# A change to a kernel

A Trainium2 kernel in raw Bass for eight cores. Each change is traced through the code before it is run; then its result is given, and at the end why.

## The inputs

From the reference program:

~~~python
kernel_name = 'mk_seq_preln_d1_jaxref_2048_523892'
def setup_inputs(seed: int = 0):
    np.random.seed(seed)
    _w = jnp.asarray
    def _L0_attn_setup():
        import jax, jax.numpy as jnp
        import numpy as np
        DIM = 2048
        N_HEAD = 16
        HEAD_DIM = DIM // N_HEAD
        key = jax.random.key(seed)
        k1, k2, k3 = jax.random.split(key, 3)
        B, N = (8, 4096)
        x = jax.random.normal(k1, (B, N, DIM), dtype=jnp.float32)
        w_qkv = jax.random.normal(k2, (3 * DIM, DIM), dtype=jnp.float32) * DIM ** (-0.5)
        w_proj = jax.random.normal(k3, (DIM, DIM), dtype=jnp.float32) * DIM ** (-0.5)
        return {'x': x, 'w_qkv': w_qkv, 'w_proj': w_proj}
    _L0_attn_in = _L0_attn_setup()
    def _L0_ffn_setup():
        import jax, jax.numpy as jnp
        import numpy as np
        LHS_BITS = 8
        RHS_BITS = 8
        def fake_quant(x, bits, axes):
            qmax = 2.0 ** (bits - 1) - 1.0
            amax = jnp.max(jnp.abs(x), axis=axes, keepdims=True)
            scale = jnp.where(amax > 0, amax / qmax, jnp.ones_like(amax))
            q = jnp.clip(jnp.round(x / scale), -qmax, qmax) * scale
            return x + jax.lax.stop_gradient(q - x)
        key = jax.random.key(seed)
        k1, k2, k3 = jax.random.split(key, 3)
        B, S, D, F = (4, 2048, 2048, 2048)
        x = jax.random.normal(k1, (B, S, D), dtype=jnp.float32)
        kernel = jax.random.normal(k2, (D, F), dtype=jnp.float32) * (1.0 / np.sqrt(D))
        bias = jax.random.normal(k3, (F,), dtype=jnp.float32) * 0.02
        return {'x': x, 'kernel': kernel, 'bias': bias}
    _L0_ffn_in = _L0_ffn_setup()
    _d = {
        "L0_attn_x": _L0_attn_in["x"],
        "L0_attn_w_qkv": _L0_attn_in["w_qkv"],
        "L0_attn_w_proj": _L0_attn_in["w_proj"],
        "L0_ffn_kernel": _L0_ffn_in["kernel"],
        "L0_ffn_bias": _L0_ffn_in["bias"],
    }
    _x0 = _d["L0_attn_x"]
    _d["L0_attn_x"] = jax.random.normal(jax.random.fold_in(jax.random.key(seed), 1), (1, 8192, 2048), dtype=_x0.dtype)
    del _x0
    return _d
~~~

## The kernel

This version passes the check below. Parts that the changes do not touch are left out, as marked.

~~~python
import numpy as np
import ml_dtypes
import concourse.bass as bass
import concourse.mybir as mybir
from concourse.bass_utils import run_bass_kernel_spmd
BF = ml_dtypes.bfloat16
F32 = mybir.dt.float32
BF16 = mybir.dt.bfloat16
F16 = mybir.dt.float16
I16 = mybir.dt.int16
I8 = mybir.dt.int8
AF = mybir.ActivationFunctionType
ALU = mybir.AluOpType
AX = mybir.AxisListType
NL, D, H, HD, E = 1024, 2048, 16, 128, 6144
NT, NC, NE, NG = 8, 16, 48, 32
SCALE = float(HD) ** -0.5
EPS = 1e-5
GUARD = 1e-30
Q = 1.0 / 127.0
MAGIC = 12582912.0
NW, NX = 6, 4
HEADE, SE0, NP = 4, 6, 18
TAILE = NE - SE0 - 2 * NP
VT = 6
JOBS = ([(e, 0) for e in range(HEADE)] + [(e, 1) for e in range(HEADE)]
# ... lines 27 to 29 left out
NJ = len(JOBS)
JIDX = {jb: j for j, jb in enumerate(JOBS)}
NH = 2 * SE0
NQ = NJ - TAILE
P0 = TAILE
Y0 = P0 + 32
NS = Y0 + 32
YORD = ([(k, u) for u in range(4) for k in range(2)]
        + [(k, u) for k in range(2, NT) for u in range(4)])
YIDX = {ku: y for y, ku in enumerate(YORD)}
L0, LP = P0 + 5, 6
LASTF = ((0, 2), (2, 3), (3, 4))
LASTC = ((1536, 1792), (1792, 2048), (0, 512), (512, 1024), (1024, 1536))
SLOTB = (0, 1, 5)
def _qbank(j):
    if j >= NQ:
        return SLOTB[(j - NQ) % 3]
    if j >= NH:
        return (j - NH) % 3
    return {8: 5, 9: 1, 10: 3, 11: 2}.get(j, j % 5)
QBANK = [_qbank(j) for j in range(NJ)]
QPREV = [max([i for i in range(j) if QBANK[i] == QBANK[j]], default=None)
         for j in range(NJ)]
def wslot(e):
    if e < NW:
        return e
    if e < NW + NX:
        return e
    return (e - NW - NX) % NW
def wcount(e):
    return 16 * (1 + sum(wslot(i) == wslot(e) for i in range(e)))
PSTEPS = [(0, 0), (5, 1), (9, 2), (15, 3), (19, 4)]
PANEL = {(29 * i + a) // 4: (i, k) for i in range(NC // 2) for a, k in PSTEPS}
SETS = ((0, 1, 2), (4, 3, 5))
ORDER = (1, 5, 6, 2, 7, 3, 4)
def prod(p, m):
    return 7 * p + ORDER.index(m) + 1
def build_program():
    nc = bass.Bass("TRN2", target_bir_lowering=False,
                   dynamic_dma_scratch_size=8192)
    d_xatt = nc.dram_tensor("x_att", [NL, D], F32, kind="ExternalInput").ap()
    d_xres = nc.dram_tensor("x_res", [NL, D], F32, kind="ExternalInput").ap()
    d_wqkv = nc.dram_tensor("wqkv", [128 * NE, D], F32, kind="ExternalInput").ap()
    d_wp = nc.dram_tensor("wp", [512, 8192], F32, kind="ExternalInput").ap()
    d_wk = nc.dram_tensor("wk", [D, D], F32, kind="ExternalInput").ap()
    d_bias = nc.dram_tensor("bias", [1, D], F32, kind="ExternalInput").ap()
    d_ident = nc.dram_tensor("ident", [128, 128], F16, kind="ExternalInput").ap()
    d_idb = nc.dram_tensor("idb", [128, 128], BF16, kind="ExternalInput").ap()
    d_neg = nc.dram_tensor("neg", [128, 128], BF16, kind="ExternalInput").ap()
    d_out = nc.dram_tensor("out", [NL, D], F32, kind="ExternalOutput").ap()
    d_kq = nc.dram_tensor("kq_spill", [512, 8192], I8).ap()
    d_ks = nc.dram_tensor("ks_spill", [1, D], F32).ap()
    d_bq = nc.dram_tensor("bq_spill", [1, D], F32).ap()
    BASE = 8448
    def A(name, shape, dt, offset):
        return nc.alloc_sbuf_tensor_at(name, shape, dt, offset=BASE + offset)
# ... lines 86 to 106 left out
    idb = A("idb", [128, 128], BF16, offset=210944)
    neg = A("neg", [128, 128], BF16, offset=211200)
    cols = A("cols", [128, 312], F32, offset=211456)
    xbuf = [A(f"xbuf{t}", [128, 2048], F32,
              offset=(131072 + 8192 * t) if t < 6 else (65536 + 8192 * (t - 6)))
            for t in range(NT)]
    abuf = [A(f"abuf{i}", [128, 2048], F16, offset=81920 + 4096 * i)
            for i in range(4)]
    wkf = [A(f"wkf{i}", [128, 2048], F32, offset=163840 + 8192 * i)
           for i in range(2)]
    kqr = [A(f"kqr{i}", [128, 2048], I8, offset=212704 + 2048 * i)
           for i in range(2)]
    bw = A("bw", [32, 256], F32, offset=65536)
    kM = A("kM", [128, 256], F32, offset=204800)
    kMT = A("kMT", [128, 256], F32, offset=205824)
    kE = A("kE", [128, 512], F32, offset=204800)
    kRow = A("kRow", [128, 512], F32, offset=206848)
    kSm = A("kSm", [128, 64], F32, offset=211200)
    hst = A("hst", [128, 256], F32, offset=204800)
    sT = qT
    xqT = A("xqT", [128, 16384], BF16, offset=32768)
    yI = A("yI", [128, 16384], I16, offset=32768)
    xr = A("xr", [128, 16384], F32, offset=65536)
    kq = [A(f"kq{u}", [128, 8192], BF16,
            offset=16384 if u == 0 else 131072 + 16384 * (u - 1))
          for u in range(4)]
    V8 = [A(f"V8{i}", [128, 2048], BF16, offset=4096 * i) for i in range(2)]
# ... lines 134 to 139 left out
    def cc(i, n=1):
        return cols[:, i:i + n]
    C_BN = [0, 24]
    C_BN2 = [48, 72]
    C_MV = [96 + 2 * t for t in range(8)]
    C_RS = [112 + t for t in range(8)]
    C_NB = [120 + t for t in range(8)]
    C_KA, C_KS, C_KR = 128, 129, 130
    C_NM = [164, 168]
    C_DEN = [180, 184]
    C_RD = [188, 192]
    C_MV2 = [196 + 2 * t for t in range(8)]
    C_NMU = [212 + t for t in range(8)]
    C_RS2 = [220 + t for t in range(8)]
    C_AM = [228 + t for t in range(8)]
    C_SC = [287 + t for t in range(8)]
    C_RR = [244 + t for t in range(8)]
    C_SX = [252 + t for t in range(8)]
    C_YM = [260, 262]
    C_SY = [268 + t for t in range(8)]
    C_RY = [276 + t for t in range(8)]
    C_EPS = 284
    C_NHALF = 285
    pF = [nc.alloc_psum_tensor(f"pF{i}", [128, 512], F32) for i in range(6)]
    pH = [nc.alloc_psum_tensor(f"pH{i}", [128, 1024], F16) for i in range(2)]
# ... lines 165 to 168 left out
    def S_(name):
        if name not in sems:
            sems[name] = nc.semaphore(name).__enter__()
            cnt[name] = 0
        return sems[name]
    def inc(instr, name, k=1):
        h = S_(name)
        instr.then_inc(h, k)
        cnt[name] += k
        return (name, cnt[name])
    def wt(eng, handle):
        eng.wait_ge(S_(handle[0]), handle[1])
    def xr_half(b, h):
        c0 = 8192 * h + 1024 * b
        return xr[:, c0:c0 + 1024]
    def xr_quarter(b, u):
        c0 = 8192 * (u // 2) + 1024 * b + 512 * (u % 2)
        return xr[:, c0:c0 + 512]
    def xr_cols(b, c0, c1):
        o = 8192 * (c0 // 1024) + 1024 * b + c0 % 1024
        return xr[:, o:o + c1 - c0]
    def xr_tile(b):
        return xr.rearrange("p (h b c) -> p b h c", h=2, b=8)[:, b, :, :]
    def y_int(k):
        return yI[:, 2048 * k:2048 * (k + 1)]
    def halves(tile):
        return tile.rearrange("p (h c) -> p h c", h=2)
    def qkv_dst(e, h):
        T = (qT, kT, vT)[e // 16]
        return T.rearrange("p (x i t) -> p i x t", x=512, i=16, t=2)[
            :, e % 16, 256 * h:256 * h + 256, :]
    def qkv_src(j):
        return pF[QBANK[j]][:, :].rearrange("p (x t) -> p x t", x=256, t=2)
    def at_dst(t, hb):
        n0 = 128 * (t % 4)
        return aT.rearrange("p (h c n) -> p h c n", h=2, c=NC)[
            :, t // 4, 8 * hb:8 * hb + 8, n0:n0 + 128]
    def piece_dst(t, i):
        n0 = 128 * (t % 4) + 32 * i
        return aT.rearrange("p (h c n) -> p h c n", h=2, c=NC)[:, 1, :, n0:n0 + 32]
    def piece_cols(t):
        c0 = 96 + 32 * (t - VT)
        m2 = hst[:, c0:c0 + 8].rearrange("p (i k) -> p i k", i=4)
        return c0, m2, hst[:, c0 + 8:c0 + 12], hst[:, c0 + 12:c0 + 16]
    def pair_cols(p):
        return SE0 + 2 * p, SE0 + 2 * p + 1
    def pair_scale(p):
        return SCALE if SE0 + 2 * p < 16 else 1.0
    def bank_src(i):
        return pF[i][:, :].rearrange("p (x t) -> p x t", x=256, t=2)
    def part_src(p):
        return part[p % 2].rearrange("p (x t) -> p x t", x=256, t=2)
    def w_half(p, i, h):
        return wqb[wslot(pair_cols(p)[i])][:, 1024 * h:1024 * (h + 1)]
    def wait_pair_loaded(eng, p):
        for e in pair_cols(p):
            eng.wait_ge(S_(f"wL{wslot(e)}"), wcount(e))
    def wait_job_evac(eng, j):
        if j % 2 == 0:
            eng.wait_ge(S_("qEvV"), j // 2 + 1)
        else:
            eng.wait_ge(S_("qEvS"), j // 2 + 1)
    with nc.Block() as blk:
        @blk.sync
        def _(sync):
            for t in range(NT):
                inc(sync.dma_start(xbuf[t][:, :],
                                   d_xatt[128 * t:128 * (t + 1), :]),
                    f"xL{t}", 16)
                if t == 0:
                    inc(sync.dma_start(ident[:, :], d_ident[:, :]), "cL", 16)
            sync.wait_ge(S_("qMM"), 8)
            inc(sync.dma_start(idb[:, :], d_idb[:, :]), "cI", 16)
            inc(sync.dma_start(wkf[0][:, :], d_wk[0:128, :]), "kL0", 16)
            inc(sync.dma_start(wkf[1][:, :], d_wk[128:256, :]), "kL1", 16)
            inc(sync.dma_start(bw[:, 0:64],
                               d_bias.rearrange("o (p c) -> (o p) c", p=32)),
                "bL", 16)
            for ft in range(NC):
                if ft == 3:
                    sync.wait_ge(S_("bQ"), 1)
                    inc(sync.dma_start(
                        d_bq.rearrange("o (p c) -> (o p) c", p=32), bw[:, 0:64]),
                        "bSt", 16)
                sync.wait_ge(S_("kQ"), ft + 1)
                if ft == NC - 2:
                    inc(sync.dma_start(neg[:, :], d_neg[:, :]), "cN", 16)
                if ft + 2 < NC:
                    inc(sync.dma_start(
                        wkf[ft % 2][:, :],
                        d_wk[128 * (ft + 2):128 * (ft + 3), :]),
                        f"kL{ft % 2}", 16)
                u, f4 = ft // 4, ft % 4
                inc(sync.dma_start(
                    d_kq[128 * u:128 * (u + 1), 2048 * f4:2048 * (f4 + 1)],
                    kqr[ft % 2][:, :]), f"kSp{ft % 2}", 16)
                if ft % 2 == 1:
                    inc(sync.dma_start(d_ks[:, 128 * (ft - 1):128 * (ft + 1)],
                                       kRow[0:1, 0:256]), "kRs", 16)
            def out_store(k):
                sync.wait_ge(S_("yR"), k + 1)
                if k == NT - 2:
                    sync.wait_ge(S_("yRg"), 1)
                inc(sync.dma_start(
                    d_out[128 * k:128 * (k + 1), :].rearrange(
                        "p (h c) -> p h c", h=2), xr_tile(k)), "oS", 16)
            sync.wait_ge(S_("tO"), NG)
            sync.wait_ge(S_("bSt"), 16)
            inc(sync.dma_start(bqb[:, :], d_bq.partition_broadcast(128)),
                "bqL", 16)
            sync.wait_ge(S_("kRs"), 8 * NC)
            inc(sync.dma_start(ksb[:, :], d_ks.partition_broadcast(128)),
                "ksL", 16)
            for k in range(NT - 1):
                out_store(k)
            k = NT - 1
            for i, (c0, c1) in enumerate(LASTC):
                sync.wait_ge(S_("yRq"), i + 1)
                inc(sync.dma_start(
                    d_out[128 * k:128 * (k + 1), c0:c1],
                    xr_cols(k, c0, c1)), "oS", 16)
            sync.wait_ge(S_("oS"), 16 * (NT + 4))
        @blk.gpsimd
        def _(g):
            def wq_load(e):
                inc(g.dma_start(wqb[wslot(e)][:, :],
                                d_wqkv[128 * e:128 * (e + 1), :]),
                    f"wL{wslot(e)}", 16)
            def wp_load(u, i):
                inc(g.dma_start(wpq[u][:, 2048 * i:2048 * (i + 1)],
                                d_wp[128 * u:128 * (u + 1),
                                     2048 * i:2048 * (i + 1)]),
                    f"wpL{u}", 16)
            def rstd(t):
                g.wait_ge(S_("aVar"), t + 1)
                h = inc(g.tensor_tensor(cc(C_RS[t]), cc(C_MV[t] + 1), cc(C_NHALF),
                                        ALU.pow), "aRs")
                if t < 4:
                    wt(g, h)
                    g.wait_ge(S_("aMu"), t + 1)
                    inc(g.tensor_tensor(cc(C_NB[t]), cc(C_NB[t]), cc(C_RS[t]),
                                        ALU.mult), "aRs")
            def rstd4(t):
                g.wait_ge(S_("aVar"), t + 1)
                _, m2, rs, nb = piece_cols(t)
                h = inc(g.tensor_tensor(rs, m2[:, :, 1],
                                        cc(C_NHALF).broadcast_to([128, 4]),
                                        ALU.pow), "aRs4")
                wt(g, h)
                inc(g.tensor_tensor(nb, m2[:, :, 0], rs, ALU.mult), "aRs4")
            def kq_load(u):
                if u == 0:
                    g.wait_ge(S_("kSp0"), 128)
                    g.wait_ge(S_("kSp1"), 128)
                    g.wait_ge(S_("qMM"), NJ)
                else:
                    g.wait_ge(S_("pMM"), 28 + u)
                inc(g.dma_start(kq[u][:, :], d_kq[128 * u:128 * (u + 1), :],
                                max_dma_last_dim=2048), f"kqL{u}", 16)
            g.wait_ge(S_("vNh"), 1)
            rstd(0)
            for e in range(NW):
                if e < 5:
                    g.wait_ge(S_(f"xL{e + 1}"), 16)
                wq_load(e)
                if e < 5:
# ... lines 335 to 340 left out
            for e in range(2):
                g.wait_ge(S_("qMM"), JIDX[(e, 1)] + 1)
                wq_load(e + NW + NX)
            for e in range(2, NW):
                g.wait_ge(S_("qMM"), JIDX[(e, 1)] + 1)
                wq_load(e + NW + NX)
            for p in range(2, NP):
                e = NW + NX + NW + 2 * (p - 2)
                if e < NE:
                    g.wait_ge(S_("sMM"), prod(p, 4))
                    wq_load(e)
                    wq_load(e + 1)
            g.wait_ge(S_("sMM"), prod(NP - 1, 5))
            wp_load(0, 0)
            wp_load(0, 1)
            g.wait_ge(S_("sMM"), prod(NP - 1, 6))
            wp_load(0, 2)
            wp_load(0, 3)
            g.wait_ge(S_("sMM"), prod(NP - 1, 4))
            for i in range(4):
                wp_load(1, i)
            g.wait_ge(S_("kQ"), NC - 1)
            wp_load(2, 0)
            wp_load(2, 1)
            g.wait_ge(S_("kQ"), NC)
            wp_load(2, 2)
            wp_load(2, 3)
            def norm(n):
                g.wait_ge(S_("vRc"), n + 1)
                e3 = Ebuf[n % 2].rearrange("p (j n) -> p j n", j=4)
                rb = cc(C_RD[n % 2], 4).unsqueeze(2).broadcast_to([128, 4, 128])
                inc(g.tensor_tensor(e3, e3, rb, ALU.mult), "gNm")
            for n in range(NG):
                norm(n)
                if n < 4:
                    g.wait_ge(S_("qMM"), JIDX[(NE - TAILE + n, 1)] + 1)
                    wp_load(3, n)
                if n == 16:
                    kq_load(0)
# ... lines 380 to 396 left out
        def _(s):
            def norm(t):
                s.wait_ge(S_("aRs"), 2 * t + 2)
                inc(s.activation(abuf[t % 4][:, :], xbuf[t][:, :], AF.Identity,
                                 bias=cc(C_NB[t]), scale=cc(C_RS[t])), "aN")
            def norm4(t):
                s.wait_ge(S_("aRs4"), 2 * (t - VT) + 2)
                s.wait_ge(S_("aT"), 2 * (t - 3))
                _, _, rs, nb = piece_cols(t)
                for i in range(4):
                    cs = slice(512 * i, 512 * (i + 1))
                    inc(s.activation(abuf[t % 4][:, cs], xbuf[t][:, cs], AF.Identity,
                                     bias=nb[:, i:i + 1], scale=rs[:, i:i + 1]), "aN4")
            def at_evac(t):
                s.wait_ge(S_("aT"), 2 * t + 2)
                src = pH[1][:, :].rearrange("p (c n) -> p c n", c=8)
                inc(s.copy(at_dst(t, 1), src), "aEvS")
            def q_evac(j):
                e, h = JOBS[j]
                s.wait_ge(S_("qMM"), j + 1)
                if e < 16:
                    inc(s.activation(qkv_dst(e, h), qkv_src(j), AF.Copy,
                                     scale=SCALE), "qEvS" if j % 2 else "qEvV")
                else:
                    inc(s.copy(qkv_dst(e, h), qkv_src(j)), "qEvS")
            def u_seed(p):
                b1, b2, _ = SETS[p % 2]
                s.wait_ge(S_("sMM"), prod(p, 1))
                if p >= 2:
                    s.wait_ge(S_("sC12"), p - 1)
                else:
                    wait_job_evac(s, (9, 10)[p])
                inc(s.copy(pF[b2][:, :], pF[b1][:, :]), "sU1")
            def m5_part(p):
                s.wait_ge(S_("sMM"), prod(p, 5))
                inc(s.activation(part[p % 2][:, :], pB[p % 2], AF.Copy,
                                 scale=pair_scale(p)), "sP5")
            def u2_seed(p):
                _, b2, b3 = SETS[p % 2]
                s.wait_ge(S_("sMM"), prod(p, 6))
                if p < 2:
                    wait_job_evac(s, (11, 8)[p])
                inc(s.copy(pF[b3][:, :], pF[b2][:, :]), "sU2")
            def c11(p):
                e1, _ = pair_cols(p)
                if e1 == 16:
                    s.wait_ge(S_("bSt"), 16)
                s.wait_ge(S_("sMM"), prod(p, 2))
                inc(s.activation(qkv_dst(e1, 0), bank_src(SETS[p % 2][0]), AF.Copy,
                                 scale=pair_scale(p)), "sC11")
            def u3_part(p):
                s.wait_ge(S_("sMM"), prod(p, 7))
                if p >= 1:
                    s.wait_ge(S_("sC22"), p)
                inc(s.activation(part2[:, :], pF[SETS[p % 2][2]][:, :], AF.Copy,
                                 scale=pair_scale(p)), "sU3")
            def c21(p):
                _, e2 = pair_cols(p)
                s.wait_ge(S_("sMM"), prod(p, 4))
                inc(s.activation(qkv_dst(e2, 0), bank_src(SETS[p % 2][2]), AF.Copy,
                                 scale=pair_scale(p)), "sC21")
            def exps(g):
                s.wait_ge(S_("vMx"), g + 1)
                if g >= 2:
                    s.wait_ge(S_("vTr"), g - 1)
                for j in range(4):
                    cs = slice(128 * j, 128 * (j + 1))
                    i = s.activation(Ebuf[g % 2][:, cs], pF[3 + g % 2][:, cs],
                                     AF.Exp, bias=cc(C_NM[g % 2] + j),
                                     accum_out=cc(C_DEN[g % 2] + j))
                inc(i, "sEx")
            def mask(g):
                if g == 0:
                    s.wait_ge(S_("cN"), 16)
                    s.wait_ge(S_("sC12"), NP)
                if g >= 2:
                    s.wait_ge(S_("sEx"), g - 1)
                inc(s.copy(pF[3 + g % 2].rearrange("p (j n) -> p j n", j=4),
                           neg[:, :].unsqueeze(1).broadcast_to([128, 4, 128])), "sMk")
            def xres_load(b):
                s.wait_ge(S_("tS"), 4 * b + 4)
                s.wait_ge(S_("vP"), 2 * b + 2)
                inc(s.dma_start(
                    xr_tile(b), d_xres[128 * b:128 * (b + 1), :].rearrange(
                        "p (h c) -> p h c", h=2)), f"xrL{b}", 16)
            def st_evac(g):
                s.wait_ge(S_("tO"), g + 1)
                inc(s.copy(sT[:, 512 * g:512 * (g + 1)], pF[2][:, :]), "sSt")
            def lt_evac(n):
                s.wait_ge(S_("lT"), n + 1)
                inc(s.copy(xqT[:, 1024 * n:1024 * (n + 1)], pL), "lE")
            def l_center(b, h):
                cs = slice(1024 * h, 1024 * (h + 1))
                if h == 0:
                    s.wait_ge(S_("lMu"), b + 1)
                    if b >= 1:
                        s.wait_ge(S_("lQ"), 2 * b)
                inc(s.activation(zb[:, cs], xr_half(b, h), AF.Identity,
                                 bias=cc(C_NMU[b])), "lC")
            def l_rstd(b):
                h = inc(s.activation(cc(C_RS2[b]), cc(C_MV2[b] + 1), AF.Ln,
                                     bias=cc(C_EPS)), "sS")
                wt(s, h)
                inc(s.activation(cc(C_RS2[b]), cc(C_RS2[b]), AF.Exp,
                                 scale=-0.5), "lRs")
            def l_round(b, h):
                cs = slice(1024 * h, 1024 * (h + 1))
                if h == 0:
                    s.wait_ge(S_("lR"), b + 1)
                inc(s.activation(zb[:, cs], zb[:, cs], AF.Copy,
                                 bias=MAGIC, scale=cc(C_RR[b])), "lZ")
            def y_round(k):
                s.wait_ge(S_("yS"), k + 1)
                inc(s.activation(y_int(k), tt[k % 3][:, :], AF.Relu,
                                 scale=cc(C_RY[k])), "yZ")
# ... lines 512 to 574 left out
        def _(v):
# ... lines 576 to 590 left out
            def norm(t):
                v.wait_ge(S_("aRs"), t + 5)
                v.wait_ge(S_("aT"), 2 * (t - 3))
                inc(v.tensor_scalar(abuf[t % 4][:, :], xbuf[t][:, :], cc(C_MV[t]),
                                    cc(C_RS[t]), ALU.subtract, ALU.mult), "aN")
# ... lines 596 to 625 left out
            def x_transp(t):
                for i in range(4):
                    v.wait_ge(S_("aN4"), 4 * (t - VT) + i + 1)
                    inc(v.transpose(piece_dst(t, i),
                                    abuf[t % 4][:, 512 * i:512 * (i + 1)]), "aTd")
            def at_evac(t, both=False):
                v.wait_ge(S_("aT"), 2 * t + 1)
                src = pH[0][:, :].rearrange("p (c n) -> p c n", c=8)
                inc(v.tensor_copy(at_dst(t, 0), src), "aEvV")
                if both:
                    v.wait_ge(S_("aT"), 2 * t + 2)
                    src = pH[1][:, :].rearrange("p (c n) -> p c n", c=8)
                    inc(v.tensor_copy(at_dst(t, 1), src), "aEvS")
            def q_evac(j):
                e, h = JOBS[j]
                v.wait_ge(S_("qMM"), j + 1)
                if e < 16:
                    inc(v.tensor_scalar(qkv_dst(e, h), qkv_src(j), SCALE, None,
                                        ALU.mult), "qEvV")
                else:
                    inc(v.tensor_copy(qkv_dst(e, h), qkv_src(j)), "qEvV")
            def scale_of(amax, sc, rc, name):
                h = inc(v.tensor_scalar(sc, amax, Q, GUARD, ALU.mult, ALU.max),
                        "vS")
                wt(v, h)
                return inc(v.reciprocal(rc, sc), name)
            def bias_quant():
                hz = inc(v.memset(bw[:, 64:256], 0.0), "vS")
                v.wait_ge(S_("bL"), 16)
                wt(v, hz)
                h = inc(v.reduce_max(bw[:, 64:65], bw[:, 0:64], AX.X,
                                     apply_absolute_value=True), "vS")
                wt(v, h)
                h = inc(v.transpose(bw[:, 96:128], bw[:, 64:96]), "vS")
                wt(v, h)
                h = inc(v.reduce_max(bw[0:1, 192:193], bw[0:1, 96:128], AX.X), "vS")
                wt(v, h)
                h = scale_of(bw[0:1, 192:193], bw[0:1, 193:194], bw[0:1, 194:195],
                             "vS")
                wt(v, h)
                h0 = inc(v.tensor_copy(bw[0:1, 128:160],
                                       bw[0:1, 194:195].broadcast_to([1, 32])), "vS")
                h1 = inc(v.tensor_copy(bw[0:1, 160:192],
                                       bw[0:1, 193:194].broadcast_to([1, 32])), "vS")
                wt(v, h0)
                wt(v, h1)
                h = inc(v.transpose(bw[:, 64:128], bw[:, 128:192]), "vS")
                wt(v, h)
                h = inc(v.tensor_scalar(bw[:, 0:64], bw[:, 0:64], bw[:, 64:65], MAGIC,
                                        ALU.mult, ALU.add), "vS")
                wt(v, h)
                inc(v.tensor_scalar(bw[:, 0:64], bw[:, 0:64], MAGIC, bw[:, 96:97],
                                    ALU.subtract, ALU.mult), "bQ")
            def k_max(ft):
                v.wait_ge(S_(f"kL{ft % 2}"), 16 * (ft // 2 + 1))
                c0 = 128 * (ft % 2)
                w3 = wkf[ft % 2].rearrange("p (c n) -> p n c", c=NC)
                return inc(v.reduce_max(kM[:, c0:c0 + 128], w3, AX.X,
                                        apply_absolute_value=True), "vS")
            def k_scale(i, h0, h1):
                wt(v, h0)
                wt(v, h1)
                h = inc(v.transpose(kMT[:, :], kM[:, :]), "vS")
                wt(v, h)
                h = inc(v.tensor_reduce(
                    kSm[:, 0:8], kMT.rearrange("p (j n) -> p j n", j=8), AX.X,
                    ALU.max), "vS")
                wt(v, h)
                for q in range(1, 4):
                    h = inc(v.tensor_copy(kSm[0:32, 8 * q:8 * q + 8],
                                          kSm[32 * q:32 * q + 32, 0:8]), "vS")
                wt(v, h)
                h = inc(v.tensor_reduce(
                    kSm[0:32, 32:40],
                    kSm[0:32, 0:32].rearrange("p (q j) -> p j q", q=4), AX.X,
                    ALU.max), "vS")
                wt(v, h)
                h = inc(v.tensor_scalar(kSm[0:32, 40:48], kSm[0:32, 32:40], Q,
                                        GUARD, ALU.mult, ALU.max), "vS")
                wt(v, h)
                h = inc(v.reciprocal(kSm[0:32, 48:56], kSm[0:32, 40:48]), "vS")
                wt(v, h)
                for q in range(1, 4):
                    h = inc(v.tensor_copy(kSm[32 * q:32 * q + 32, 40:56],
                                          kSm[0:32, 40:56]), "vS")
                wt(v, h)
                h = inc(v.tensor_copy(
                    kE.rearrange("p (j n) -> p j n", j=16),
                    kSm[:, 40:56].unsqueeze(2).broadcast_to([128, 16, 32])),
                    "vS")
                wt(v, h)
                if i >= 1:
                    v.wait_ge(S_("kRs"), 16 * i)
                return inc(v.transpose(kRow[:, :], kE[:, :]), "vS")
            def k_quant(ft, h):
                wt(v, h)
                if ft >= 2:
                    v.wait_ge(S_(f"kSp{ft % 2}"), 16 * (ft // 2))
                c0 = 256 + 128 * (ft % 2)
                rb = kRow[:, c0:c0 + 128].unsqueeze(1).broadcast_to([128, NC, 128])
                inc(v.tensor_tensor(kqr[ft % 2].rearrange("p (c n) -> p c n", c=NC),
                                    wkf[ft % 2].rearrange("p (c n) -> p c n", c=NC),
                                    rb, ALU.mult), "kQ")
            kh = {}
            def panel(spot):
                if spot not in PANEL:
                    return
                i, k = PANEL[spot]
                if k < 2:
                    kh[k] = k_max(2 * i + k)
                elif k == 2:
                    kh[2] = k_scale(i, kh[0], kh[1])
                else:
                    k_quant(2 * i + k - 3, kh[2])
            def x_sum(m):
                a11, a21, a12, a22 = (aT[:, 4096 * i:4096 * (i + 1)]
                                      for i in range(4))
                if m == 2:
                    v.wait_ge(S_("vSx"), 1)
                elif m == 4:
                    v.wait_ge(S_("vSx"), 2)
                elif m == 3:
                    v.wait_ge(S_("qMM"), NH)
                    v.wait_ge(S_("vSx"), 3)
                out, i0, i1 = {
                    1: (tA[1][:, :], a12, a11),
                    2: (tA[2][:, :], a22, tA[1][:, :]),
                    4: (tA[4][:, :], a21, tA[2][:, :]),
                    3: (a12, a22, a12)}[m]
                inc(v.tensor_tensor(out, i0, i1, ALU.subtract), "vSx")
            def x_back():
                a12, a22 = (aT[:, 4096 * i:4096 * (i + 1)] for i in (2, 3))
                v.wait_ge(S_("sMM"), prod(NP - 1, 7))
                inc(v.tensor_tensor(a12, a22, a12, ALU.subtract), "vXb")
            def w_sum(p, m):
                a11, a12 = w_half(p, 0, 0), w_half(p, 0, 1)
                a21, a22 = w_half(p, 1, 0), w_half(p, 1, 1)
                if m == 0:
                    wait_pair_loaded(v, p)
                elif m == 1:
                    v.wait_ge(S_("wS"), 4 * p + 1)
                elif m == 3:
                    v.wait_ge(S_("wS"), 4 * p + 2)
                if p >= 1:
                    v.wait_ge(S_("sMM"), prod(p - 1, (5, 6, 7, 3)[m]))
                i0, i1, op = ((a21, a22, ALU.add),
                              (wS[0][:, :], a11, ALU.subtract),
                              (a11, a21, ALU.subtract),
                              (a12, wS[1][:, :], ALU.subtract))[m]
                inc(v.tensor_tensor(wS[m][:, :], i0, i1, op), "wS")
            def c22(p):
                e1, e2 = pair_cols(p)
                if e1 == 16:
                    v.wait_ge(S_("bSt"), 16)
                v.wait_ge(S_("sMM"), prod(p, 5))
                v.wait_ge(S_("sU3"), p + 1)
                inc(v.scalar_tensor_tensor(
                    qkv_dst(e2, 1), pB[p % 2].rearrange(
                        "p (x t) -> p x t", x=256, t=2), pair_scale(p),
                    part2.rearrange("p (x t) -> p x t", x=256, t=2),
                    ALU.mult, ALU.add), "sC22")
            def c12(p):
                e1, _ = pair_cols(p)
                v.wait_ge(S_("sMM"), prod(p, 3))
                v.wait_ge(S_("sP5"), p + 1)
                inc(v.scalar_tensor_tensor(
                    qkv_dst(e1, 1), bank_src(SETS[p % 2][1]), pair_scale(p),
                    part_src(p), ALU.mult, ALU.add), "sC12")
            def row_max(g):
                v.wait_ge(S_("tS"), g + 1)
                inc(v.tensor_reduce(
                    cc(C_NM[g % 2], 4),
                    pF[3 + g % 2].rearrange("p (j n) -> p j n", j=4), AX.X,
                    ALU.max, negate=True), "vMx")
            def a_recip(g):
                v.wait_ge(S_("sEx"), g + 1)
                if g >= 2:
                    v.wait_ge(S_("gNm"), g - 1)
                inc(v.reciprocal(cc(C_RD[g % 2], 4), cc(C_DEN[g % 2], 4)),
                    "vRc")
            def a_transp(g):
                v.wait_ge(S_("gNm"), g + 1)
                if g == 0:
                    v.wait_ge(S_("kRs"), 8 * NC)
                if g >= 2:
                    v.wait_ge(S_("tO"), g - 1)
                inc(v.transpose(aTT[g % 2][:, :], Ebuf[g % 2][:, :]), "vTr")
            def v8_evac(m):
                v.wait_ge(S_("vP"), m + 1)
                if m >= 4:
                    v.wait_ge(S_("tO"), 2 * m - 6)
                inc(v.tensor_copy(
                    V8[(m // 2) % 2][:, 1024 * (m % 2):1024 * (m % 2) + 1024],
                    pV), "vE")
            def p_evac(b, u):
                v.wait_ge(S_("pMM"), 4 * b + u + 1)
                if u == 0:
                    v.wait_ge(S_(f"xrL{b}"), 16)
                xq4 = xr_quarter(b, u)
                h = inc(v.tensor_tensor(xq4, pF[SLOTB[(P0 + 4 * b + u) % 3]][:, :], xq4,
                                        ALU.add), "pEv")
                wt(v, h)
                return inc(v.bn_stats(cc(C_BN2[b % 2] + 6 * u, 6), xq4), "vS")
            def l_mean(b, h):
                wt(v, h)
                h = inc(v.bn_aggr(cc(C_MV2[b], 2), cc(C_BN2[b % 2], 24)), "vS")
                wt(v, h)
                inc(v.tensor_scalar(cc(C_NMU[b]), cc(C_MV2[b]), -1.0, None,
                                    ALU.mult), "lMu")
            def l_max(b, h):
                cs = slice(1024 * h, 1024 * (h + 1))
                v.wait_ge(S_("lC"), 2 * b + h + 1)
                return inc(v.reduce_max(cc(C_AM[b] + 8 * h), zb[:, cs], AX.X,
                                        apply_absolute_value=True), "vS")
            def l_scale(b, h0, h1):
                wt(v, h0)
                wt(v, h1)
# ... lines 843 to 849 left out
            def l_quant(b, h):
                cs = slice(1024 * h, 1024 * (h + 1))
                v.wait_ge(S_("lZ"), 2 * b + h + 1)
                if b >= 1:
                    v.wait_ge(S_("lT"), 2 * b - 1 + h)
                inc(v.tensor_scalar(qx[:, cs], zb[:, cs], MAGIC, None,
                                    ALU.subtract), "lQ")
# ... lines 857 to 867 left out
            def y_bias(h, cs):
                wt(v, h)
                t7 = tt[(NT - 1) % 3][:, cs]
                return inc(v.tensor_tensor(t7, t7, bqb[:, cs], ALU.add), "vS")
            def y_scale(k):
                v.wait_ge(S_("yB"), YIDX[(k, 3)] + 1)
                h = inc(v.reduce_max(cc(C_YM[k % 2]), tt[k % 3][:, :], AX.X),
                        "vS")
                wt(v, h)
                scale_of(cc(C_YM[k % 2]), cc(C_SY[k]), cc(C_RY[k]), "yS")
            def y_add_half(k):
                v.wait_ge(S_("yZ"), k + 1)
                h0 = xr_half(k, 0)
                inc(v.scalar_tensor_tensor(h0, y_int(k)[:, 0:1024], cc(C_SY[k]), h0,
                                           ALU.mult, ALU.add), "yR")
            def y_add(k):
                v.wait_ge(S_("yZ"), k + 1)
                inc(v.scalar_tensor_tensor(xr_tile(k), halves(y_int(k)),
                                           cc(C_SY[k]), xr_tile(k), ALU.mult,
                                           ALU.add), "yR")
# ... lines 888 to 909 left out
            v.wait_ge(S_("qEvV"), 2)
            for j in range(4, NH, 2):
                q_evac(j)
                if j >= 6:
                    x_sum({6: 1, 8: 2, 10: 4}[j])
# ... lines 915 to 918 left out
            w_sum(0, 2)
            w_sum(0, 3)
            for p in range(NP):
                if p + 1 < NP:
                    w_sum(p + 1, 0)
                    w_sum(p + 1, 1)
                panel(3 * p)
                c22(p)
                if p + 1 < NP:
                    w_sum(p + 1, 2)
                panel(3 * p + 1)
                if p == 1:
                    bias_quant()
                elif p == NP - 1:
                    x_back()
                c12(p)
                if p + 1 < NP:
                    w_sum(p + 1, 3)
                panel(3 * p + 2)
            for j in range(NH, NQ):
                if j % 2 == 0:
                    q_evac(j)
                panel(3 * NP + j - NH)
            for sl in range(NS + 1):
                if sl < NG:
                    row_max(sl)
                if 1 <= sl <= NG:
                    a_transp(sl - 1)
                f = sl - 1
                if 0 <= f < TAILE and (NQ + f) % 2 == 0:
                    q_evac(NQ + f)
                if P0 <= f < Y0:
                    b, u = (f - P0) // 4, (f - P0) % 4
# ... lines 952 to 1027 left out
        def _(tn):
            def a_transpose(t):
                tn.wait_ge(S_("aN"), t + 1)
                for hb in range(2):
                    if t >= 1:
                        tn.wait_ge(S_("aEvV" if hb == 0 else "aEvS"), t)
                    for j in range(8):
                        c = 8 * hb + j
# ... lines 1036 to 1039 left out
            def q_part(j, c0, c1):
                e, h = JOBS[j]
                if c0 == 0:
# ... lines 1043 to 1046 left out
                    if j == NH:
                        tn.wait_ge(S_("sC11"), NP - 1)
                    elif j == NH + 1:
                        tn.wait_ge(S_("sC12"), NP - 1)
                    elif j == NH + 2:
                        tn.wait_ge(S_("sC21"), NP - 1)
                    elif j == NQ:
                        tn.wait_ge(S_("vXb"), 1)
                    elif j == NQ + 2:
                        tn.wait_ge(S_("sC21"), NP)
                for c in range(c0, c1):
                    mm = tn.matmul(pF[QBANK[j]][:, :],
# ... lines 1059 to 1132 left out
            def scores(g):
                if g == 0:
                    tn.wait_ge(S_("qEvV"), NQ // 2)
                    tn.wait_ge(S_("qEvS"), NQ // 2)
                    tn.wait_ge(S_("sC11"), NP)
                    tn.wait_ge(S_("sC21"), NP)
                if g == 16:
                    tn.wait_ge(S_("qEvV"), NJ // 2)
                    tn.wait_ge(S_("qEvS"), NJ // 2)
                    tn.wait_ge(S_("sC12"), NP)
                    tn.wait_ge(S_("sC22"), NP)
                tn.wait_ge(S_("sMk"), g + 1)
                for j in range(4):
# ... lines 1146 to 1150 left out
            def v_transpose(m):
                if m == 0:
                    tn.wait_ge(S_("cI"), 16)
                    tn.wait_ge(S_("sC22"), NP)
                else:
                    tn.wait_ge(S_("vE"), m)
# ... lines 1157 to 1161 left out
            def l_transpose(n):
                tn.wait_ge(S_("lQ"), n + 1)
                if n >= 1:
                    tn.wait_ge(S_("lE"), n)
                for j in range(8):
                    c0 = 1024 * (n % 2) + 128 * j
                    tr = tn.transpose(pL[:, 128 * j:128 * (j + 1)],
                                      qx[:, c0:c0 + 128], idb[:, :])
                inc(tr, "lT")
# ... lines 1171 to 1183 left out
            def p_part(b, u, c0, c1):
                f = P0 + 4 * b + u
                if c0 == 0:
# ... lines 1187 to 1190 left out
                    if f - 3 < P0:
                        wait_job_evac(tn, NQ + f - 3)
                    else:
                        tn.wait_ge(S_("pEv"), f - 3 - P0 + 1)
# ... lines 1195 to 1245 left out
            def warm(n):
                for i in range(n):
                    tn.matmul(pF[5][:, :], aTT[0][:, 0:128], aTT[0][:, :],
                              start=True, stop=True)
# ... lines 1250 to 1310 left out
_CACHE = {}
# ... lines 1312 to 1328 left out
    neg = m.astype(BF)
# ... lines 1330 to 1354 left out
def kernel(L0_attn_x, L0_attn_w_qkv, L0_attn_w_proj, L0_ffn_kernel, L0_ffn_bias):
    in_maps, rows_all = _host_inputs(L0_attn_x, L0_attn_w_qkv, L0_attn_w_proj,
                                     L0_ffn_kernel, L0_ffn_bias)
    if "p" not in _CACHE:
        _CACHE["p"] = build_program()
    res = run_bass_kernel_spmd(_CACHE["p"], in_maps, core_ids=list(range(8)))
    out = np.empty((1, 8192, 2048), dtype=np.float32)
    for k in range(8):
        out[0, rows_all[k]] = res.results[k]["out"]
    return out
~~~

## The check

Each version is built for the chip and then run in the instruction-level simulator with its race detector on. The run must end, and the outputs must be finite and agree with the reference within bounds. A version can fail by a data race, a semaphore race, a deadlock, NaN or inf, wrong values, a read of memory that it has not written, or a refusal by the build. The simulator fills memory that was never written with NaN and refuses most reads of bytes that still belong to an earlier tile. The race detector takes semaphore waits and drains, with what follows from them, as order. Queue order serves between TensorE's matmuls and transposes, except in the row-tile case below; on another engine it does not order a compute instruction's write after an earlier compute instruction's read, whatever the distance. It also counts as data races, when nothing orders them, two engines on one PSUM bank and 32-partition quadrant, reads included; two matmuls from different row tiles of one tiling mode into one bank and quadrant; and two Pool instructions in which different Q7 cores both read or both write the same 16 partitions, the cores being counted from each operand's start partition. A wait on an engine's compute instruction covers its earlier compute instructions. Most reads of SBUF or PSUM bytes last written under another tensor's name are refused, padding included.

## Change 1, to the kernel above

~~~diff
--- before.py
+++ after.py
@@ -58,8 +58,9 @@
     return (e - NW - NX) % NW
 def wcount(e):
     return 16 * (1 + sum(wslot(i) == wslot(e) for i in range(e)))
-PSTEPS = [(0, 0), (5, 1), (9, 2), (15, 3), (19, 4)]
-PANEL = {(29 * i + a) // 4: (i, k) for i in range(NC // 2) for a, k in PSTEPS}
+BP = 3
+KMAX = {i + (i >= BP): i for i in range(NC)}
+KQUANT = {p + 1: i for p, i in KMAX.items()}
 SETS = ((0, 1, 2), (4, 3, 5))
 ORDER = (1, 5, 6, 2, 7, 3, 4)
 def prod(p, m):
@@ -117,11 +118,13 @@
     kqr = [A(f"kqr{i}", [128, 2048], I8, offset=212704 + 2048 * i)
            for i in range(2)]
     bw = A("bw", [32, 256], F32, offset=65536)
-    kM = A("kM", [128, 256], F32, offset=204800)
-    kMT = A("kMT", [128, 256], F32, offset=205824)
-    kE = A("kE", [128, 512], F32, offset=204800)
-    kRow = A("kRow", [128, 512], F32, offset=206848)
-    kSm = A("kSm", [128, 64], F32, offset=211200)
+    kM = A("kM", [128, 128], F32, offset=204800)
+    kMT = A("kMT", [128, 128], F32, offset=205312)
+    kE = A("kE", [128, 128], F32, offset=205824)
+    kRow = [A(f"kRow{i}", [128, 128], F32, offset=206848 + 512 * i)
+            for i in range(2)]
+    kRec = A("kRec", [128, 128], F32, offset=207872)
+    kSm = A("kSm", [128, 32], F32, offset=208384)
     hst = A("hst", [128, 256], F32, offset=204800)
     sT = qT
     xqT = A("xqT", [128, 16384], BF16, offset=32768)
@@ -237,22 +240,22 @@
                     f"xL{t}", 16)
                 if t == 0:
                     inc(sync.dma_start(ident[:, :], d_ident[:, :]), "cL", 16)
+            sync.wait_ge(S_("aN"), 6)
+            inc(sync.dma_start(wkf[0][:, :], d_wk[0:128, :]), "kL0", 16)
+            inc(sync.dma_start(wkf[1][:, :], d_wk[128:256, :]), "kL1", 16)
             sync.wait_ge(S_("qMM"), 8)
             inc(sync.dma_start(idb[:, :], d_idb[:, :]), "cI", 16)
-            inc(sync.dma_start(wkf[0][:, :], d_wk[0:128, :]), "kL0", 16)
-            inc(sync.dma_start(wkf[1][:, :], d_wk[128:256, :]), "kL1", 16)
+            inc(sync.dma_start(neg[:, :], d_neg[:, :]), "cN", 16)
             inc(sync.dma_start(bw[:, 0:64],
                                d_bias.rearrange("o (p c) -> (o p) c", p=32)),
                 "bL", 16)
             for ft in range(NC):
-                if ft == 3:
+                if ft == BP:
                     sync.wait_ge(S_("bQ"), 1)
                     inc(sync.dma_start(
                         d_bq.rearrange("o (p c) -> (o p) c", p=32), bw[:, 0:64]),
                         "bSt", 16)
                 sync.wait_ge(S_("kQ"), ft + 1)
-                if ft == NC - 2:
-                    inc(sync.dma_start(neg[:, :], d_neg[:, :]), "cN", 16)
                 if ft + 2 < NC:
                     inc(sync.dma_start(
                         wkf[ft % 2][:, :],
@@ -262,9 +265,8 @@
                 inc(sync.dma_start(
                     d_kq[128 * u:128 * (u + 1), 2048 * f4:2048 * (f4 + 1)],
                     kqr[ft % 2][:, :]), f"kSp{ft % 2}", 16)
-                if ft % 2 == 1:
-                    inc(sync.dma_start(d_ks[:, 128 * (ft - 1):128 * (ft + 1)],
-                                       kRow[0:1, 0:256]), "kRs", 16)
+                inc(sync.dma_start(d_ks[:, 128 * ft:128 * (ft + 1)],
+                                   kRow[ft % 2][0:1, :]), f"kRs{ft % 2}", 16)
             def out_store(k):
                 sync.wait_ge(S_("yR"), k + 1)
                 if k == NT - 2:
@@ -276,7 +278,8 @@
             sync.wait_ge(S_("bSt"), 16)
             inc(sync.dma_start(bqb[:, :], d_bq.partition_broadcast(128)),
                 "bqL", 16)
-            sync.wait_ge(S_("kRs"), 8 * NC)
+            sync.wait_ge(S_("kRs0"), 8 * NC)
+            sync.wait_ge(S_("kRs1"), 8 * NC)
             inc(sync.dma_start(ksb[:, :], d_ks.partition_broadcast(128)),
                 "ksL", 16)
             for k in range(NT - 1):
@@ -325,6 +328,31 @@
                     g.wait_ge(S_("pMM"), 28 + u)
                 inc(g.dma_start(kq[u][:, :], d_kq[128 * u:128 * (u + 1), :],
                                 max_dma_last_dim=2048), f"kqL{u}", 16)
+            def k_chain(i):
+                g.wait_ge(S_("kA"), i + 1)
+                for q in range(1, 4):
+                    h = inc(g.tensor_copy(kSm[0:32, 4 * q:4 * q + 4],
+                                          kSm[32 * q:32 * q + 32, 0:4]), "gC")
+                wt(g, h)
+                for j in range(4):
+                    h = inc(g.tensor_scalar(
+                        kSm[0:32, 16 + j:17 + j], kSm[0:32, j:j + 1],
+                        kSm[0:32, 4 + j:5 + j], kSm[0:32, 8 + j:9 + j],
+                        ALU.max, ALU.max), "gC")
+                wt(g, h)
+                for j in range(4):
+                    h = inc(g.tensor_scalar(
+                        kSm[0:32, 24 + j:25 + j], kSm[0:32, 16 + j:17 + j],
+                        kSm[0:32, 12 + j:13 + j], GUARD, ALU.max, ALU.max), "gC")
+                wt(g, h)
+                h = inc(g.tensor_scalar(kSm[0:32, 28:32], kSm[0:32, 24:28], Q,
+                                        GUARD, ALU.mult, ALU.max), "gC")
+                wt(g, h)
+                for q in range(4):
+                    c = g.tensor_copy(
+                        kE[32 * q:32 * q + 32, :].rearrange("p (j n) -> p j n", j=4),
+                        kSm[0:32, 28:32].unsqueeze(2).broadcast_to([32, 4, 32]))
+                inc(c, "kE")
             g.wait_ge(S_("vNh"), 1)
             rstd(0)
             for e in range(NW):
@@ -344,12 +372,22 @@
             for e in range(2, NW):
                 g.wait_ge(S_("qMM"), JIDX[(e, 1)] + 1)
                 wq_load(e + NW + NX)
-            for p in range(2, NP):
+            for p in range(NP):
+                if p in KMAX:
+                    k_chain(KMAX[p])
+                if p < 2:
+                    continue
                 e = NW + NX + NW + 2 * (p - 2)
                 if e < NE:
                     g.wait_ge(S_("sMM"), prod(p, 4))
                     wq_load(e)
                     wq_load(e + 1)
+            g.wait_ge(S_("kQ"), NC - 1)
+            wp_load(2, 0)
+            wp_load(2, 1)
+            g.wait_ge(S_("kQ"), NC)
+            wp_load(2, 2)
+            wp_load(2, 3)
             g.wait_ge(S_("sMM"), prod(NP - 1, 5))
             wp_load(0, 0)
             wp_load(0, 1)
@@ -359,12 +397,6 @@
             g.wait_ge(S_("sMM"), prod(NP - 1, 4))
             for i in range(4):
                 wp_load(1, i)
-            g.wait_ge(S_("kQ"), NC - 1)
-            wp_load(2, 0)
-            wp_load(2, 1)
-            g.wait_ge(S_("kQ"), NC)
-            wp_load(2, 2)
-            wp_load(2, 3)
             def norm(n):
                 g.wait_ge(S_("vRc"), n + 1)
                 e3 = Ebuf[n % 2].rearrange("p (j n) -> p j n", j=4)
@@ -678,65 +710,29 @@
                                     ALU.subtract, ALU.mult), "bQ")
             def k_max(ft):
                 v.wait_ge(S_(f"kL{ft % 2}"), 16 * (ft // 2 + 1))
-                c0 = 128 * (ft % 2)
                 w3 = wkf[ft % 2].rearrange("p (c n) -> p n c", c=NC)
-                return inc(v.reduce_max(kM[:, c0:c0 + 128], w3, AX.X,
-                                        apply_absolute_value=True), "vS")
-            def k_scale(i, h0, h1):
-                wt(v, h0)
-                wt(v, h1)
+                h = inc(v.reduce_max(kM[:, :], w3, AX.X,
+                                     apply_absolute_value=True), "vS")
+                wt(v, h)
                 h = inc(v.transpose(kMT[:, :], kM[:, :]), "vS")
                 wt(v, h)
-                h = inc(v.tensor_reduce(
-                    kSm[:, 0:8], kMT.rearrange("p (j n) -> p j n", j=8), AX.X,
-                    ALU.max), "vS")
-                wt(v, h)
-                for q in range(1, 4):
-                    h = inc(v.tensor_copy(kSm[0:32, 8 * q:8 * q + 8],
-                                          kSm[32 * q:32 * q + 32, 0:8]), "vS")
-                wt(v, h)
-                h = inc(v.tensor_reduce(
-                    kSm[0:32, 32:40],
-                    kSm[0:32, 0:32].rearrange("p (q j) -> p j q", q=4), AX.X,
-                    ALU.max), "vS")
-                wt(v, h)
-                h = inc(v.tensor_scalar(kSm[0:32, 40:48], kSm[0:32, 32:40], Q,
-                                        GUARD, ALU.mult, ALU.max), "vS")
-                wt(v, h)
-                h = inc(v.reciprocal(kSm[0:32, 48:56], kSm[0:32, 40:48]), "vS")
-                wt(v, h)
-                for q in range(1, 4):
-                    h = inc(v.tensor_copy(kSm[32 * q:32 * q + 32, 40:56],
-                                          kSm[0:32, 40:56]), "vS")
-                wt(v, h)
-                h = inc(v.tensor_copy(
-                    kE.rearrange("p (j n) -> p j n", j=16),
-                    kSm[:, 40:56].unsqueeze(2).broadcast_to([128, 16, 32])),
-                    "vS")
-                wt(v, h)
-                if i >= 1:
-                    v.wait_ge(S_("kRs"), 16 * i)
-                return inc(v.transpose(kRow[:, :], kE[:, :]), "vS")
-            def k_quant(ft, h):
+                inc(v.tensor_reduce(
+                    kSm[:, 0:4], kMT.rearrange("p (j n) -> p j n", j=4), AX.X,
+                    ALU.max), "kA")
+            def k_quant(ft):
+                v.wait_ge(S_("kE"), ft + 1)
+                if ft >= 2:
+                    v.wait_ge(S_(f"kRs{ft % 2}"), 16 * (ft // 2))
+                h = inc(v.transpose(kRow[ft % 2][:, :], kE[:, :]), "vS")
+                wt(v, h)
+                h = inc(v.reciprocal(kRec[:, :], kRow[ft % 2][:, :]), "vS")
                 wt(v, h)
                 if ft >= 2:
                     v.wait_ge(S_(f"kSp{ft % 2}"), 16 * (ft // 2))
-                c0 = 256 + 128 * (ft % 2)
-                rb = kRow[:, c0:c0 + 128].unsqueeze(1).broadcast_to([128, NC, 128])
+                rb = kRec[:, :].unsqueeze(1).broadcast_to([128, NC, 128])
                 inc(v.tensor_tensor(kqr[ft % 2].rearrange("p (c n) -> p c n", c=NC),
                                     wkf[ft % 2].rearrange("p (c n) -> p c n", c=NC),
                                     rb, ALU.mult), "kQ")
-            kh = {}
-            def panel(spot):
-                if spot not in PANEL:
-                    return
-                i, k = PANEL[spot]
-                if k < 2:
-                    kh[k] = k_max(2 * i + k)
-                elif k == 2:
-                    kh[2] = k_scale(i, kh[0], kh[1])
-                else:
-                    k_quant(2 * i + k - 3, kh[2])
             def x_sum(m):
                 a11, a21, a12, a22 = (aT[:, 4096 * i:4096 * (i + 1)]
                                       for i in range(4))
@@ -806,7 +802,8 @@
             def a_transp(g):
                 v.wait_ge(S_("gNm"), g + 1)
                 if g == 0:
-                    v.wait_ge(S_("kRs"), 8 * NC)
+                    v.wait_ge(S_("kRs0"), 8 * NC)
+                    v.wait_ge(S_("kRs1"), 8 * NC)
                 if g >= 2:
                     v.wait_ge(S_("tO"), g - 1)
                 inc(v.transpose(aTT[g % 2][:, :], Ebuf[g % 2][:, :]), "vTr")
@@ -922,23 +919,24 @@
                 if p + 1 < NP:
                     w_sum(p + 1, 0)
                     w_sum(p + 1, 1)
-                panel(3 * p)
+                else:
+                    k_quant(KQUANT[p])
                 c22(p)
                 if p + 1 < NP:
                     w_sum(p + 1, 2)
-                panel(3 * p + 1)
-                if p == 1:
-                    bias_quant()
-                elif p == NP - 1:
+                else:
                     x_back()
                 c12(p)
                 if p + 1 < NP:
                     w_sum(p + 1, 3)
-                panel(3 * p + 2)
-            for j in range(NH, NQ):
-                if j % 2 == 0:
-                    q_evac(j)
-                panel(3 * NP + j - NH)
+                    if p in KQUANT:
+                        k_quant(KQUANT[p])
+                if p in KMAX:
+                    k_max(KMAX[p])
+                if p == BP:
+                    bias_quant()
+            for j in range(NH, NQ, 2):
+                q_evac(j)
             for sl in range(NS + 1):
                 if sl < NG:
                     row_max(sl)
~~~

### Trace

1. The diff in order.
 - Constants: `PSTEPS`/`PANEL` go. `BP = 3`, `KMAX` = {0:0, 1:1, 2:2, 4:3, …, 16:15}, `KQUANT` = {1:0, 2:1, 3:2, 5:3, …, 17:15}.
 - SBUF: `kM` 204800, `kMT` 205312, `kE` 205824 (512 bytes each), `kRow0/1` 206848 and 207360, `kRec` 207872, `kSm` 208384 to 208512.
 - Sync: `wkf` loads move up behind `aN` >= 6; `neg` moves up behind `qMM` >= 8; `kRs` splits by parity, one store per tile.
 - GpSimd: new `k_chain` in the `p` loop (`kA`, `gC`, `kE`); `wp_load(2, *)` moves up.
 - Vector: `k_max` ends in `kA`; `k_quant` waits on `kE`; `k_scale` and `panel` go; `bias_quant` moves to p=3; `a_transp` waits on both `kRs` semaphores.

2. Early `wkf` load. `wkf[0]` at 163840 is `xbuf4`, and `wkf[1]` at 172032 is `xbuf5`. Can the load overwrite x still being read? `aN` is incremented by `norm` on Scalar, whose wait of 2t+2 fits t=0..3, and on Vector, whose `t + 5` gives 9 and 10 for t=4,5. Tiles 6 and 7 use `aN4`. Six increments in all, so the value 6 needs every one, the two Vector reads included. The statistics of tiles 4 and 5 precede those norms through `aVar` and `aRs`. stats is left out, but its results feed the norms. Ordered.

3. Early `neg`, at 211200 to 211456. The old `kSm` lived there; the new one ends at 208512. `mask(0)` still waits `cN` 16. `idb`, directly below, ends at 211200. `cols` begins at 211456. No printed tensor overlaps it.

4. Other new bytes. `kM` and `kMT` cover `hst`. `kM` is first written at the end of p=0, later than before, and after `x_transp` waited on `aN4`, hence after the last printed reads of `hst`. `kRow0/1` fill 206848 to 207872, the same bytes the old row store read; `kRec` and `kSm` lie in the old `kRow` tail. Each is fully written under its own name before reading: `kSm` columns 0:4 by Vector, 4:16 by copies, 16:20, 24:28 and 28:32 by the chain. `kE` gets all 128 partitions from four copies.

5. Values. `kMT` is the 32×32 block transpose, so `kSm[32q+c, j]` is the maximum of column 32j+c over quadrant q. The copies place quadrant q at columns 4q+j; two `tensor_scalar` rounds take the maximum of j, 4+j, 8+j, then 12+j and `GUARD`. Multiplying by Q gives the scale. `kE[32q+c, 32j+n]` = scale(c, j); the transpose gives `kRow[32q+r, 32j+c]` = scale(32j+c) on every partition. `kRec` inverts it. `d_ks` gets row 0 in 128 columns per tile. The old meaning is kept.

6. GpSimd hazards. The Trainium skill's GPSIMD reference says consecutive Pool instructions are no barrier between Q7 cores. Each dependent stage has `wt(g, h)` with the running `gC` count, so all increments of the previous stage are required. Do different cores touch the same partitions? Every chain operand spans 32 partitions from a quadrant start, so partitions 32q..32q+15 always meet the first core from that start. The 128-partition instructions, such as `rstd`, `rstd4` and `norm`, assign cores otherwise. `rstd` and `rstd4` reach `kA` through Scalar/Vector norms and `aN4`; Pool `norm(0)` waits `vRc`, later on Vector than the wait on `kE` 16. Separated. Operands are fp32 SBUF, pointer scalars `[32,1]` on the input's start partition.

7. Reuse between trips. Tile 0: p=0 `k_max(0)` raises `kA` to 1; chain 0 raises `kE` to 1; at p=1 `k_quant(0)` waits 1, then `k_max(1)` follows. Does `k_max(1)` overwrite `kSm[:, 0:4]` or `kMT` under a reader? Vector has waited `kE` 1, the chain's last instruction, which itself followed `kA` 1. Does chain 1 overwrite `kE` during the transpose? It waits `kA` 2, which covers the earlier Vector instructions. `kRec`: tile 0's multiply reads it and tile 1's reciprocal writes it; the `wt` on the `vS` handles inside `k_max(1)` lies between and covers the multiply. Middle, tile 3: `k_quant(2)` at p=3, `k_max(3)` at p=4, `k_quant(3)` at p=5, same order. Last: `k_max(15)` at p=16, `k_quant(15)` in the `else` at p=17.

8. `kRow` and stores. `k_quant(2)` waits `kRs0` 16, the store of tile 0. Tile 2's store follows `kQ` 3, so it cannot contribute; one store per semaphore is in flight at that wait. `k_quant(14)` waits 112, from seven stores. Final total 8 × 16 = 128 = `8 * NC` each, matching sync and `a_transp`. `kSp` and `kL` keep the same one-in-flight form: tile ft+2 is loaded after `kQ` ft+1.

9. Cycles. Is `k_quant(0)` blocked by GpSimd's earlier waits? Those need `qMM` for head jobs only, before the products. At p=4 chain 3 needs `prod(2,4)` and `prod(3,4)` first; Vector asks for `kE` 4 only at p=5, after supplying `w_sum` through p=6. At the end, `kE` 16 needs `prod(15,4)`, whose sums date from p=14. Loads at GpSimd p, for p=2 to 14, serve pair p+3, needed by Vector in iteration p+2, while the chain needs only `kA` from iteration p. No cycle; product itself is left out.

10. Bias. Sync stops at ft=3 for `bQ`; before it lies `kQ` 3, met at p=3 by `k_quant(2)`, then `bias_quant` runs. `c22(5)`, where e1 = 16, waits `bSt` at p=5. Tile 5's load comes after `bQ` and `kQ` 4, the latter at p=5; `k_max(5)` is at p=6. Satisfied.

11. `wp_load(2, *)`. It keeps `kQ` 15 and 16, the last reads of `wkf[0]` and `wkf[1]`, and loses the queue-inherited `prod(17, …)` waits. The address of `wpq[2]` is left out; the retained waits match two 8192-byte halves over the two `wkf` tiles. GpSimd waits there only for `k_quant(15)`, whose chain is already done, so `prod(17,5)` is not held up.

12. Forecast. No failure follows from the printed lines. The riskiest new access is Vector/GpSimd reuse of `kSm` and `kE`, closed by `v.wait_ge(S_("kE"), ft + 1)` before the next `kA`. The residual doubt is hidden aliasing of `wpq[2]` and of the early `wkf` and `neg` bytes. A pass is expected.

Verdict before the run: it passes the check (chance of passing: 82 in 100).

### Result

The version passed the check. It also gave the right result on a Trainium2 chip.

## Why change 1 passed

A near version failed with a semaphore race:

~~~text
SemaphoreRace: DVE (I-1901) waits for semaphore $118 kRs >= 16, which can be met by SP (I-142) (incremented it to 16) and also by SP (I-146) (incremented it to 32): on hardware the wait may pass after either.
~~~

From that version to this one:

~~~diff
--- before.py
+++ after.py
@@ -267,5 +267,5 @@
                     kqr[ft % 2][:, :]), f"kSp{ft % 2}", 16)
                 inc(sync.dma_start(d_ks[:, 128 * ft:128 * (ft + 1)],
-                                   kRow[ft % 2][0:1, :]), "kRs", 16)
+                                   kRow[ft % 2][0:1, :]), f"kRs{ft % 2}", 16)
             def out_store(k):
                 sync.wait_ge(S_("yR"), k + 1)
@@ -279,5 +279,6 @@
             inc(sync.dma_start(bqb[:, :], d_bq.partition_broadcast(128)),
                 "bqL", 16)
-            sync.wait_ge(S_("kRs"), 16 * NC)
+            sync.wait_ge(S_("kRs0"), 8 * NC)
+            sync.wait_ge(S_("kRs1"), 8 * NC)
             inc(sync.dma_start(ksb[:, :], d_ks.partition_broadcast(128)),
                 "ksL", 16)
@@ -722,5 +723,5 @@
                 v.wait_ge(S_("kE"), ft + 1)
                 if ft >= 2:
-                    v.wait_ge(S_("kRs"), 16 * (ft - 1))
+                    v.wait_ge(S_(f"kRs{ft % 2}"), 16 * (ft // 2))
                 h = inc(v.transpose(kRow[ft % 2][:, :], kE[:, :]), "vS")
                 wt(v, h)
@@ -802,5 +803,6 @@
                 v.wait_ge(S_("gNm"), g + 1)
                 if g == 0:
-                    v.wait_ge(S_("kRs"), 16 * NC)
+                    v.wait_ge(S_("kRs0"), 8 * NC)
+                    v.wait_ge(S_("kRs1"), 8 * NC)
                 if g >= 2:
                     v.wait_ge(S_("tO"), g - 1)
~~~

The easiest place to break was the reuse of `kRow[ft % 2]`. `k_quant(2)` transposes into `kRow[0]`, whose row 0 the tile 0 store may still be reading, and the tile 1 store can be in flight at the same moment: `kQ` 2 lets Sync issue it before Vector reaches `k_quant(2)`.

The near version put every store on `kRs` and waited `16 * (ft - 1)`, which is 16 only at ft=2. Its message names DVE I-1901 and two SP increments, to 16 by I-142 and to 32 by I-146. By those values these are the stores of tiles 0 and 1. The wait could not tell which store had met it.

The rule comes from the message: one wait may not also be met by an increment that it did not count and that is ordered neither after the wait nor after the increments it counted. The Trainium skill's DMA reference agrees and asks for one semaphore per in-flight slot, since two DMAs sharing one can fill each other's count.

`f"kRs{ft % 2}"` on the store, with `v.wait_ge(S_(f"kRs{ft % 2}"), 16 * (ft // 2))`, closes it. At ft=2 only tile 0's store can have raised `kRs0`. Tile 2's store needs `kQ` 3, which follows this wait. At ft=14 the wait is 112, from the seven earlier even tiles. The near version on a chip was not run.

The trace in hindsight. The forecast was right. Step 8 decided it: it found one store per semaphore in flight at each wait, which is exactly what the near version lacked.

Step 11 is false where it says the loads of `wp_load(2, *)` lose "the queue-inherited `prod(17, …)` waits". At p=17, e = 6 + 4 + 6 + 30 = 46, below 48, so GpSimd still runs `g.wait_ge(S_("sMM"), prod(p, 4))`, value 126, before them. That is the last product of pair 17, so the later waits for `prod(NP - 1, 5)` and `prod(NP - 1, 6)` are already met.

Step 2 leaned on the left-out statistics code, and step 11 on the unprinted place of `wpq[2]`. The passing run leaves no reported hazard at either.

To carry over. When per-tile DMA stores replace one store per pair and a wait aims at an older store while a newer one may be in flight, check that each semaphore has only one store outstanding at that wait, for instance by splitting it by buffer slot.
